# A change to a kernel

A Trainium2 kernel in raw Bass. Each change is traced through the code before it is run; then its result is given, and at the end why.

## The inputs

From the reference program:

~~~python
kernel_name = 'mk_prb_d1_jaxref_r2_8697a6'
~~~

The reference program's inputs, by name, type and shape:

~~~text
L0_attn_x: float32 [4, 1024, 1024]
L0_attn_Wq: float32 [1024, 1024]
L0_attn_bq: float32 [1024]
L0_attn_Wk: float32 [1024, 1024]
L0_attn_bk: float32 [1024]
L0_attn_Wv: float32 [1024, 1024]
L0_attn_bv: float32 [1024]
L0_attn_Wg: float32 [1024, 1024]
L0_attn_bg: float32 [1024]
L0_attn_Wo: float32 [1024, 1024]
L0_attn_bo: float32 [1024]
L0_attn_gn_w: float32 [1024]
L0_attn_gn_b: float32 [1024]
L0_attn_decay: float32 [16]
L0_ffn_weight: float32 [1024, 1024]
L0_ffn_bias: float32 [1024]
L0_ffn_x_tensor_scale: float32 []
~~~

## The kernel

This version passes the check below. Parts that the changes do not touch are left out, as marked.

~~~python
from contextlib import ExitStack
import numpy as np
import concourse.bass as bass
from concourse import mybir
F32 = mybir.dt.float32
F16 = mybir.dt.float16
BF16 = mybir.dt.bfloat16
I32 = mybir.dt.int32
ALU = mybir.AluOpType
ACT = mybir.ActivationFunctionType
AX_X = mybir.AxisListType.X
ds = bass.ds
P = 128
BATCH, SEQ, E = 4, 1024, 1024
HEADS = 16
HD = E // HEADS
PAIRS = HEADS // 2
KT = E // P
HK = KT // 2
GROUP = 512
CH = GROUP // P
GROUPS = BATCH * SEQ // GROUP
VW = HD + 1
SUB = 64
SUBS = GROUP // SUB
BLK = 16
NB = GROUP // BLK
# ... lines 28 to 33 left out
SLICES = 2 * len(MATS)
BATCHES = PAIRS // 2 + 1
# ... lines 36 to 40 left out
START, FIRST, SECOND, THIRD, MIDDLE, TAIL = range(6)
QUANTIZE = (SECOND, THIRD)
BODIES = (0, CH, CH, CH, CH * (GROUPS - 3), CH)
# ... lines 44 to 51 stand in the diff
    "gated": (1, 2, 2, 2, 2, 0), "y_ready": (1, 2, 2, 2, 2, 0),
    "xn_ready": (4, 1, 1, 1, 1, 0), "xq_ready": (1, 1, 1, 1, 1, 0),
    "xhi_ready": (8, 1, 1, 1, 1, 0), "xlo_ready": (1, 1, 1, 1, 1, 0), "xT_full": (8, 0, 0, 0, 0, 0), "xnT_ready": (8, 0, 0, 0, 0, 0),
# ... lines 55 to 67 stand in the diff
PRIMED_POOL = ("gated", "y_ready", "xlo_ready")
PRIMED_SP = ("out_stored", "xq_moved", "xqf_moved", "x_moved")
PRIMED = PRIMED_PE + PRIMED_ACT + PRIMED_DVE + PRIMED_POOL + PRIMED_SP
def at(name, phase, body, k):
    unit = 16 if name in DMA else 1
    if phase == START:
        return ((name in PRIMED) + k) * unit
    base = PER[name][START] + sum(PER[name][f] * BODIES[f] for f in range(FIRST, phase))
# ... lines 76 to 94 stand in the diff
    elif phase == TAIL:
        for i in range(CH):
            body(TAIL, i, 0, i, GROUPS)
    else:
        group = {SECOND: 1, THIRD: 2}[phase]
        with eng.Fori(0, BODIES[phase]) as i:
            body(phase, i, group % 2, i, group)
def build(nc, a):
    with ExitStack() as ctx:
        def sb(name, shape, dt=F32):
            return ctx.enter_context(nc.sbuf_tensor(name, shape, dt))
        def bank(name):
            return ctx.enter_context(nc.psum_tensor(name, [P, GROUP], F32))
        xnT = sb("xnT", [P, 2, 2, KT, GROUP], F16)
        yT = sb("yT", [P, 2, 2, PAIRS, GROUP], F16)
        wo = sb("wo", [P, 2, KT, E], F16)
        wf = sb("wf", [P, KT, E], BF16)
# ... lines 112 to 119 stand in the diff
        lam = sb("lam", [P, PAIRS])
        out_bias = sb("out_bias", [P, E])
        cols = sb("cols", [P, 7])
        maxs = sb("maxs", [P, 53])
        alls = sb("alls", [P, 53])
        found = sb("found", [P, BATCHES, 2, 7])
        back = sb("back", [P, BATCHES, 2, 7])
# ... lines 127 to 131 left out
        kT = sb("kT", [P, GROUP])
        kparts = sb("kparts", [P, 2, GROUP], F16)
        qparts = sb("qparts", [P, 2, GROUP], F16)
        v_bias = sb("v_bias", [P, E])
        qT = sb("qT", [P, 2, GROUP])
        gate = sb("gate", [P, 2, GROUP])
        kn = sb("kn", [P, CH, 2, HD])
        v1 = sb("v1", [P, CH, 4, VW])
        probs = sb("probs", [P, 2, CH, P])
        state = sb("state", [P, SUBS, VW])
        gn = sb("gn", [P, GROUP])
        work = sb("work", [P, GROUP])
# ... lines 144 to 147 left out
        xm = sb("xm", [P, GROUP])
        xq = sb("xq", [P, E], BF16)
        xhl = sb("xhl", [P, 2, E], F16)
        ftile = sb("ftile", [P, E])
# ... lines 152 to 158 stand in the diff
        x_r6, w_ts, w_r6, ffn_scale, out_scale, y_gain, y_least = (col(i) for i in range(7))
        const = {name: consts[:, first:first + n] for name, (first, n) in CONSTS.items()}
        ident, ages, causal, pos, dec_h, dec_c, left, x_ts = (const[name] for name in (
            "ident", "ages", "causal", "pos", "dec_h", "dec_c", "left", "ts"))
        bias = const["bias"].rearrange("p (n r) -> p n r", n=4)
        gnp = const["gnp"].rearrange("p (n r) -> p n r", n=2)
# ... lines 165 to 168 left out
        four = ctx.enter_context(nc.psum_tensor("four", [P, 4, GROUP], F32))
        sc = [four[:, 0], four[:, 1]]
        ao = [four[:, 2], four[:, 3]]
        s = {name: ctx.enter_context(nc.semaphore(name)) for name in PER}
        const_in = ctx.enter_context(nc.semaphore("const_in"))
        bias_in = ctx.enter_context(nc.semaphore("bias_in"))
        raw_in = [ctx.enter_context(nc.semaphore(f"raw_in{c}")) for c in range(SLICES)]
        stored = [ctx.enter_context(nc.semaphore(f"stored{c}")) for c in range(SLICES)]
        bounded = ctx.enter_context(nc.semaphore("bounded"))
        summed = ctx.enter_context(nc.semaphore("summed"))
        sums_read = ctx.enter_context(nc.semaphore("sums_read"))
        ones_set = ctx.enter_context(nc.semaphore("ones_set"))
        row_max = ctx.enter_context(nc.semaphore("row_max"))
        row_turned = ctx.enter_context(nc.semaphore("row_turned"))
        f_in = [ctx.enter_context(nc.semaphore(f"f_in{j}")) for j in range(2)]
        f_spread = ctx.enter_context(nc.semaphore("f_spread"))
        f_turned = ctx.enter_context(nc.semaphore("f_turned"))
        scales = ctx.enter_context(nc.semaphore("scales"))
        s["scale_step"] = ctx.enter_context(nc.semaphore("scale_step"))
        hi_done = ctx.enter_context(nc.semaphore("hi_done"))
        lo_done = ctx.enter_context(nc.semaphore("lo_done"))
        masked = ctx.enter_context(nc.semaphore("masked"))
        ages_scaled = ctx.enter_context(nc.semaphore("ages_scaled"))
        tables = ctx.enter_context(nc.semaphore("tables"))
        x_in = [ctx.enter_context(nc.semaphore(f"x_in{j}")) for j in range(CH)]
        xq1_kept = ctx.enter_context(nc.semaphore("xq1_kept"))
        xq1_back = ctx.enter_context(nc.semaphore("xq1_back"))
        late_in = [ctx.enter_context(nc.semaphore(f"late_in{j}")) for j in range(2)]
        late_out = [ctx.enter_context(nc.semaphore(f"late_out{j}")) for j in range(2)]
        bias_sum = ctx.enter_context(nc.semaphore("bias_sum"))
# ... lines 199 to 204 stand in the diff
        raw = wf[:].rearrange("p a b -> p (a b)").bitcast(F32), yT[:, 1].rearrange("p a b c -> p (a b c)").bitcast(F32)
        raw = [raw[c // 4][:, c % 4 * E:(c % 4 + 1) * E] for c in range(SLICES)]
        def halves(b, c):
            if b == 0 and c < 4:
                return wring[:, c].rearrange("p b k x -> p b (k x)")
            return wo[:, :, c, :]
# ... lines 211 to 216 stand in the diff
        slice_sums = ao[0][:, GROUP - SLICES:GROUP]
        xs = [xt[:], probs[:].rearrange("p a b c -> p (a b c)"), ftile[:], qT[:].rearrange("p a b -> p (a b)")]
        x_banks = [four[:, 2], four[:, 3], four[:, 0], four[:, 1], tp[0], tp[1], mm[0], mm[1]]
        late_x = [xqT[:, 0], xnT[:, 1, 0].rearrange("p k t -> p (k t)").bitcast(BF16).rearrange(
            "p (c k t) -> p c k t", c=CH, k=KT)]
        late_bufs = [xt, ftile]
        late_banks = [sc, ao]
        late_res = probs[:].rearrange("p a b c -> p (a b c)")
        def increment(bk, k):
# ... lines 226 to 228 left out
            first = CH * SUB + c % 2 * VW
            return sc[c // 2][:, first:first + VW]
        block = ctx.enter_context(nc.Block())
        def waiter(eng, phase, body):
            return lambda name, k: eng.wait_ge(s[name], at(name, phase, body, k))
        @block.sync
        def _(sp):
            for name in PRIMED_SP:
                sp.sem_inc(s[name], 16)
# ... lines 238 to 252 left out
                sp.dma_start(xs[t], a["x"][t * P:(t + 1) * P, :]).then_inc(x_in[t], 16)
            for c in range(SLICES):
# ... lines 255 to 261 stand in the diff
                def load_x(ahead):
                    first = group * GROUP + GROUP + q * P + ahead * P
                    sp.dma_start(xt[:], a["x"][ds(first, P), :]).then_inc(s["x_loaded"], 16)
                def load_f():
                    sp.dma_start(ftile[:], a["w_f"][f_rows, :]).then_inc(s["f_loaded"], 16)
                def load_f_raw(t):
                    if t > 1:
                        sp.wait_ge(s["f_max"], at("f_max", START, 0, t - 1))
# ... lines 270 to 272 left out
                def move_x_parts():
                    w("xlo_ready", 1)
                    for j in range(2):
                        sp.dma_start(xnT[:, 1 - parity, j, :, ds(q * P, P)], xhl[:, j, :], transpose=True)\
                          .then_inc(s["x_moved"], 16)
# ... lines 278 to 283 stand in the diff
                      .then_inc(s["xqf_moved"], 16)
                def load_slice(u, n):
                    w(f"mm{n % 2}_full", mm_use(u, n))
# ... lines 287 to 299 left out
                def load_residual(body):
                    sp.wait_ge(s["res_biased"], at("res_biased", TAIL, body, 0))
                    sp.dma_start(late_res, a["x"][ds((GROUPS - 1) * GROUP + body * P, P), :])\
                      .then_inc(s["res_loaded"], 16)
                def load_late(j, body):
                    sp.wait_ge(late_out[j], 16 * body)
                    sp.dma_start(late_bufs[j][:], a["out"][ds(j * GROUP + body * P, P), :]).then_inc(late_in[j], 16)
                def store_late(j):
                    w("late_ready", j + 1)
                    sp.dma_start(a["out"][ds(j * GROUP + i * P, P), :], late_bufs[j][:]).then_inc(late_out[j], 16)
# ... lines 310 to 320 left out
                if phase == TAIL:
# ... lines 322 to 330 left out
                    sp.dma_start(a["out"][rows, :], res[:]).then_inc(s["out_stored"], 16)
                    return
                if phase == FIRST:
# ... lines 334 to 373 left out
                    load_fs(F_TILES[i][1])
                    if i == 1:
# ... lines 376 to 381 stand in the diff
                w("out_stored", 0)
                sp.dma_start(res[:], a["x"][rows, :]).then_inc(s["res_loaded"], 16)
# ... lines 384 to 416 stand in the diff
                load_raw(1, c)
                store_parts(0, c)
            for phase in (FIRST, SECOND, THIRD, MIDDLE, TAIL):
                if phase == SECOND:
                    sp.wait_ge(s["xq_moved"], at("xq_moved", SECOND, 0, 0))
# ... lines 422 to 434 stand in the diff
                sp.wait_ge(late_out[j], 16 * CH)
        @block.gpsimd
        def _(pool):
            for name in PRIMED_POOL:
                pool.sem_inc(s[name], 1)
# ... lines 440 to 445 left out
            pool.wait_ge(tables, 1)
            nc.gpsimd.tensor_tensor(dmask[:], dmask[:], causal.unsqueeze(1).broadcast_to([P, HEADS, SUB]),
# ... lines 448 to 454 stand in the diff
                    nc.gpsimd.tensor_tensor(parts[:, 1], full, parts[:, 0], ALU.subtract)\
                      .then_inc(s["kq_split"], 1)
                def decay_q(u):
                    w("kq_split", 2 * u + 2)
                    factor = qfac[:, ds(q * 2 + u, 1), :].broadcast_to([P, CH, P])
                    nc.gpsimd.tensor_tensor(qT[:, u].rearrange("p (c t) -> p c t", c=CH),
# ... lines 461 to 474 stand in the diff
                def add_biases():
                    w("res_loaded", 1)
                    if phase == TAIL:
                        w("out_stored", 0)
                    nc.gpsimd.tensor_tensor(res[:], late_res if phase == TAIL else res[:], out_bias[:],
                                            ALU.add).then_inc(s["res_biased"], 1)
                def bias_v(j):
                    w("mm1_free", j + 1)
                    pool.sem_inc(pool_turn, 1)
                    out = v1[:, 2 * j:2 * j + 2, :, 0:HD]
                    rows = v_bias[:, ds(q * (2 * P), 2 * P)].rearrange("p (h d) -> p h d", d=HD)
                    nc.gpsimd.tensor_tensor(out, out, rows.unsqueeze(1).broadcast_to([P, 2, 4, HD]), ALU.add)\
                      .then_inc(s["v_ready"], 1)
# ... lines 488 to 514 stand in the diff
                act.sem_inc(s[name], 1)
            act.wait_ge(const_in, 16)
            nc.scalar.activation(kfac[:], dec_h, ACT.Exp, scale=left)
# ... lines 518 to 521 left out
            def copy_x_hi(t, j):
                w("xT_full", 2 * t + j + 1)
                nc.scalar.activation(xnT[:, 0, 0, j * HK:(j + 1) * HK, t * P:(t + 1) * P],
                                     x_banks[2 * t + j][:].rearrange("p (k t) -> p k t", k=HK),
                                     ACT.Copy).then_inc(s["xhi_ready"], 1)
            def square(b, slices):
                for c in slices:
# ... lines 529 to 534 left out
                    nc.scalar.activation(halves(b, c)[:, 0].bitcast(BF16), raw[c], ACT.Square,
                                         accum_out=maxs[:, at_slice:at_slice + 1]).then_inc(bounded, 1)
            def scale_of(b, c):
                return o_up[:, c:c + 1] if b == BATCHES - 1 else up[:, b, c // 4, c % 4:c % 4 + 1]
            def split_hi(b, slices):
                act.wait_ge(scales, b + 2 if b else slices[0] // 4 + 1)
                for c in slices:
                    nc.scalar.activation(halves(b, c)[:, 0], raw[c], ACT.Copy, scale=scale_of(b, c)).then_inc(hi_done, 1)
# ... lines 543 to 550 left out
            def body(phase, i, parity, q, group):
                w = waiter(act, phase, i)
                uses = bank_uses(phase)
                def pair(u):
                    return ds(q * 2 + u, 1)
                def evacuate(u, n):
                    use = g_use(phase, u) if n == 3 else mm_use(u, n)
# ... lines 558 to 563 left out
                    if n % 2 == 0:
                        nc.scalar.activation((kparts, None, qparts)[n][:, 0], mm[0][:], ACT.Identity,
                                             bias=bias[:, n, pair(u)], scale=down[:, n, pair(u)])
                    nc.scalar.activation(dst, mm[n % 2][:], ACT.Silu if n == 3 else ACT.Identity,
                                         bias=bias[:, n, pair(u)], scale=down[:, n, pair(u)])\
                      .then_inc(s[f"mm{n % 2}_free"], 1)
                def x_hi():
                    w("x_moved", 0)
                    w("xn_ready", 1)
                    nc.scalar.activation(xhl[:, 0], xt[:], ACT.Copy).then_inc(s["xhi_ready"], 1)
                def decay_k(u):
                    bk, use = uses[f"k{u}"]
                    w(f"t{bk}_full", use)
                    for h in range(2):
                        last = nc.scalar.activation(
                            kn[:, :, h, :], tp[bk][:].rearrange("p (c h d) -> p c h d", c=CH, h=2)[:, :, h, :],
                            ACT.Copy, scale=kfac[:, ds(q * 4 + 2 * u + h, 1)])
                    last.then_inc(s[f"t{bk}_free"], 1)
                def evacuate_v(j):
                    w("within", 0)
                    w("mm1_full", j + 1)
                    act.sem_inc(act_turn, 1)
# ... lines 586 to 590 left out
                def copy_v(u):
                    bk, use = uses[f"v{u}"]
# ... lines 593 to 598 stand in the diff
                        for h in range(2):
                            g = h * CH + c
                            last = nc.scalar.activation(
                                work[:, c * P + h * HD:c * P + (h + 1) * HD], ao[h][:, c * VW:c * VW + HD],
                                ACT.Identity, bias=gs[:, 1, g:g + 1], scale=gs[:, 4, g:g + 1])
# ... lines 604 to 636 stand in the diff
                evacuate(0, 1)
                if i:
                    affine(1, 1)
# ... lines 640 to 666 left out
        def _(dve):
            for name in PRIMED_DVE:
                dve.sem_inc(s[name], 1)
            here = {"phase": START, "body": 0, "n": 0, "scale_n": 0}
            def then(ins):
# ... lines 672 to 675 left out
                else:
                    ins.then_inc(s["step"], 1)
                    dve.wait_ge(s["step"], at("step", here["phase"], here["body"], here["n"]))
# ... lines 679 to 726 left out
            def x_lo(t, j):
                w("xhi_ready", 2 * t + j + 1)
                parts = (xnT[:, 0, i, j * HK:(j + 1) * HK, t * P:(t + 1) * P] for i in range(2))
                hi, lo = parts
                V.tensor_tensor(lo, x_banks[2 * t + j][:].rearrange("p (k t) -> p k t", k=HK), hi, ALU.subtract)\
                 .then_inc(s["xnT_ready"], 1)
# ... lines 733 to 750 left out
            def slice_scales(b, us, number):
                z, low, high = (f[:, b, us, :] for f in (found, back, up))
                count = us.stop - us.start
# ... lines 754 to 763 left out
                V.tensor_tensor(kq(bias), kq(bias), kq_high, ALU.mult).then_inc(scales, 1)
# ... lines 765 to 789 left out
            def split_lo(b, slices):
                for c in slices:
                    dve.wait_ge(hi_done, SLICES * b + c + 1)
                    scale = o_up[:, c:c + 1] if b == BATCHES - 1 else up[:, b, c // 4, c % 4:c % 4 + 1]
# ... lines 794 to 800 left out
            for j, src in enumerate((gnp[:, 0, :], gnp[:, 1, :], bias[:, 3, :], bias[:, 0, :], bias[:, 2, :])):
                last = V.tensor_reduce(maxs[:, EXTRA + j:EXTRA + j + 1], src, AX_X, ALU.max,
                                       apply_absolute_value=True)
# ... lines 804 to 810 stand in the diff
            then(V.reciprocal(x_r6, x_r6))
            for t in range(CH):
# ... lines 813 to 842 left out
            dve.wait_ge(bias_sum, 1)
            assert here["n"] == PER["step"][START], ("start", here["n"])
# ... lines 845 to 851 stand in the diff
                then(V.tensor_reduce(w_ts, f_max_turned, AX_X, ALU.max))
                then(V.tensor_scalar(w_ts, w_ts, 1.0 / (F8_MAX * F4_MAX), None, ALU.mult))
                then(V.tensor_scalar(w_r6, w_ts, F4_MAX, None, ALU.mult))
                then(V.tensor_tensor(ffn_scale, w_ts, x_ts, ALU.mult))
                then(V.reciprocal(w_r6, w_r6))
            def body(phase, i, parity, q, group):
                w = waiter(dve, phase, i)
                enter(phase, i)
                uses = bank_uses(phase)
                if phase == TAIL:
                    for j in range(2):
                        dve.wait_ge(late_in[j], 16 * (i + 1))
# ... lines 864 to 887 left out
                def states(u):
                    bk, use = uses[f"u{u}"]
# ... lines 890 to 899 left out
                    V.scalar_tensor_tensor(pair, state[:, SUBS - 1], decay, increment(bk, SUBS - 1),
                                           ALU.mult, ALU.add).then_inc(s[f"t{bk}_free"], 1)
# ... lines 902 to 988 left out
                else:
                    f_half(1)
                    emit_half(w, 1, "mm1", 5)
# ... lines 992 to 999 stand in the diff
                        then(V.tensor_copy(ls[:, 17:18], ls[:, 15:16]))
                assert here["n"] == PER["step"][phase], (phase, here["n"])
            def emit_half(w, h, bank, use, after=None):
                o = half(res, h)
                if after:
                    w(f"{after}_free", use)
                if h == 0:
                    w("res_biased", 1)
                w(f"{bank}_full", use)
                V.scalar_tensor_tensor(o, banks[bank][:], out_scale, o, ALU.mult, ALU.add)\
                 .then_inc(s[f"{bank}_free"], 1)
            def emit_linear(w, h, bank, use, after=None, after_use=None):
                o = half(res, h)
                if after:
                    w(f"{after}_free", after_use)
                w(f"{bank}_full", use)
                V.scalar_tensor_tensor(o, banks[bank][:], ffn_scale, o, ALU.mult, ALU.add)\
                 .then_inc(s[f"{bank}_free"], 1)
# ... lines 1018 to 1024 left out
        def _(pe):
            for name in PRIMED_PE:
                pe.sem_inc(s[name], 1)
            MM = nc.tensor.matmul
# ... lines 1029 to 1035 stand in the diff
            pe.wait_ge(row_max, 1)
            for j in range(NEXTRA):
                last = nc.tensor.transpose(turned[:, j * P:(j + 1) * P], spread[:, j * P:(j + 1) * P], ident)
            last.then_inc(row_turned, 1)
            for t in range(CH):
                w("xn_ready", t + 1)
                if t == 2:
                    pe.wait_ge(ones_set, 1)
# ... lines 1044 to 1050 left out
            def finish_half(w, parity, q, h, bank, use):
                w(f"{bank}_free", use - 1)
                out = banks[bank]
                y = yT[:, 1 - parity]
                n = 0
                for k in range(KT):
                    for yj, wj in ((0, 0), (0, 1), (1, 0)):
                        last = MM(out[:], y[:, yj, k, ds(q * P, P)],
                                  wo[:, wj, k, h * GROUP:(h + 1) * GROUP], start=(n == 0), stop=(n == 3 * KT - 1))
                        n += 1
                last.then_inc(s[f"{bank}_full"], 1)
# ... lines 1062 to 1067 left out
            def finish_linear(w, parity, q, h, bank, use):
                w(f"{bank}_free", use - 1)
                pe.wait_ge(s["xqf_moved"], at("xqf_moved", MIDDLE, 0, 0))
                linear(banks[bank][:], xqT[:, 1 - parity], q, h).then_inc(s[f"{bank}_full"], 1)
            def body(phase, i, parity, q, group):
                w = waiter(pe, phase, i)
                uses = bank_uses(phase)
# ... lines 1075 to 1081 stand in the diff
                def add_late(j):
                    if i:
                        w("late_ready", j - 1)
                    for h in range(2):
                        linear(late_banks[j][h], late_x[j], q, h).then_inc(s["late_full"], 1)
                if phase == TAIL:
                    pe.wait_ge(s["xq_moved"], i * 16 + at("xq_moved", TAIL, 0, 1 - CH))
                    add_late(0)
                    if i:
                        add_late(1)
# ... lines 1092 to 1098 stand in the diff
                    finish_half(w, parity, q, 0, "mm0", 1)
                    finish_half(w, parity, q, 1, "t0", 1)
                    return
                def project(u, n):
                    use = g_use(phase, u) if n == 3 else mm_use(u, n)
# ... lines 1104 to 1117 left out
                    last.then_inc(s[f"mm{n % 2}_full"], 1)
                def project_v(j):
# ... lines 1120 to 1132 left out
                    last.then_inc(s["mm1_full"], 1)
                def transpose_kv(u, which, src, evacuated):
                    bk, use = uses[f"{which}{u}"]
                    w(f"mm{evacuated}_free", mm_use(u, evacuated))
                    w(f"t{bk}_free", use - 1)
                    for c in range(CH):
                        last = nc.tensor.transpose(tp[bk][:, c * P:(c + 1) * P], src[:, c * P:(c + 1) * P], ident)
                    last.then_inc(s[f"t{bk}_full"], 1)
                def scores(u):
                    w("kq_split", 2 * u + 2)
                    w("probs_ready", u)
                    pe.sem_inc(pe_turn, 1)
                    for c in range(CH):
                        for kj, qj in ((0, 0), (0, 1), (1, 0)):
                            for par in range(2):
                                for h in range(2):
                                    r, out = slice(h * HD, (h + 1) * HD), slice(par * SUB, (par + 1) * SUB)
                                    at_t = slice(c * P + par * SUB, c * P + (par + 1) * SUB)
                                    last = MM(sc[h][out, c * SUB:(c + 1) * SUB], kparts[r, kj, at_t],
                                              qparts[r, qj, at_t], start=(kj + qj == 0), stop=(kj == 1))
                    last.then_inc(s["scores_full"], 1)
                def v_head(u, h):
# ... lines 1155 to 1164 stand in the diff
                    pe.sem_inc(pe_turn, 1)
                    for k in range(SUBS):
                        rows, c = slice(k % 2 * SUB, (k % 2 + 1) * SUB), k // 2
# ... lines 1168 to 1170 left out
                    last.then_inc(s[f"t{bk}_full"], 1)
                tokens = lambda k: slice(k % 2 * SUB, (k % 2 + 1) * SUB)
                columns = lambda k: slice(k // 2 * VW, (k // 2 + 1) * VW)
                def attend_within(u):
                    w("normed", u)
                    pe.sem_inc(pe_turn, 1)
# ... lines 1177 to 1181 left out
                def attend_earlier(u):
# ... lines 1183 to 1186 left out
                    pe.sem_inc(pe_turn, 1)
# ... lines 1188 to 1192 left out
                    last.then_inc(s["attn_full"], 1)
                pe.wait_ge(s["xnT_ready"], 2 * CH)
                pe.wait_ge(s["x_moved"], group * (CH * 2 * 16) + 16)
# ... lines 1196 to 1198 left out
                    sum_slices(0, 4, 4)
                if phase == FIRST:
# ... lines 1201 to 1212 stand in the diff
                    project_v(1)
                project(1, 0)
                scores(0)
                if phase == FIRST and i:
# ... lines 1217 to 1223 stand in the diff
                else:
                    project(0, 3)
                if phase == FIRST and i == 0:
                    pe.wait_ge(sums_read, 2)
                    sum_slices(1, 0, SLICES)
                state_increments(0)
# ... lines 1230 to 1236 stand in the diff
                    transpose_kv(1, "v", vT, 1)
                project(1, 3)
# ... lines 1239 to 1244 left out
                    return
                pe.wait_ge(s["y_ready"], group * (2 * CH) + 1)
# ... lines 1247 to 1258 stand in the diff
                if phase == MIDDLE:
                    finish_linear(w, parity, q, 1, "mm1", 6)
            run_phase(pe, FIRST, body)
# ... lines 1262 to 1264 left out
def kernel(**inputs):
# ... lines 1266 to 1306 left out
    a["parts"] = nc.dram_tensor("parts", (4, PAIRS + 2, P, 2 * KT * P), F16, kind="Internal").ap()
    a["xq1"] = nc.dram_tensor("xq1", (P, CH * KT * P), BF16, kind="Internal").ap()
# ... lines 1309 to 1312 left out
~~~

## The check

Each version is built for the chip and then run in the instruction-level simulator with its race detector on. The run must end, and the outputs must be finite and agree with the reference within bounds. A version can fail by a data race, a semaphore race, a deadlock, NaN or inf, wrong values, a read of memory that it has not written, or a refusal by the build. The simulator fills memory that was never written with NaN and refuses most reads of bytes that still belong to an earlier tile.

## Change 1, to the kernel above

~~~diff
--- before.py
+++ after.py
@@ -44,8 +44,10 @@
 PER = {
     "mm0_full": (1, 4, 5, 5, 5, 1), "mm0_free": (1, 4, 5, 5, 5, 1),
     "mm1_full": (1, 4, 5, 5, 6, 1), "mm1_free": (1, 4, 5, 5, 6, 1),
-    "t0_full": (0, 5, 4, 4, 4, 1), "t0_free": (1, 5, 4, 4, 4, 1),
-    "t1_full": (0, 3, 2, 2, 3, 1), "t1_free": (1, 3, 2, 2, 3, 1),
+    "t0_full": (-1, 5, 2, 2, 2, 1), "t0_free": (0, 5, 2, 2, 2, 1),
+    "t1_full": (0, 3, 0, 0, 1, 1), "t1_free": (1, 3, 0, 0, 1, 1),
+    "k_joined": (0, 0, 2, 2, 2, 0), "kn_ready": (0, 0, 2, 2, 2, 0),
+    "nhi_ready": (1, 0, 2, 2, 2, 0), "n_split": (1, 0, 2, 2, 2, 0), "n_joined": (1, 0, 2, 2, 2, 0), "gn_ready": (1, 0, 2, 2, 2, 0),
     "scores_full": (0, 2, 2, 2, 2, 0), "probs_ready": (1, 2, 2, 2, 2, 0),
     "v_ready": (0, 0, 2, 2, 2, 0), "kq_split": (0, 4, 4, 4, 4, 0), "qdec_ready": (0, 2, 2, 2, 2, 0),
     "attn_full": (1, 2, 2, 2, 2, 0), "gstats": (0, 2, 2, 2, 2, 0), "within": (0, 2, 2, 2, 2, 0), "normed": (1, 2, 2, 2, 2, 0),
@@ -55,13 +57,14 @@
     "f_max": (1, 2, 0, 0, 0, 0),
     "res_biased": (0, 0, 1, 1, 1, 1), "out_ready": (0, 0, 1, 1, 1, 1), "late_full": (0, 0, 0, 0, 0, 4), "late_added": (0, 0, 0, 0, 0, 4), "late_ready": (0, 0, 0, 0, 0, 2),
     "xqf_ready": (0, 0, 1, 1, 0, 0), "xqf_moved": (1, 0, 1, 1, 0, 0), "f_loaded": (0, 0, 1, 1, 0, 0),
+    "k_moved": (0, 0, 2, 2, 2, 0), "n_moved": (2, 0, 4, 4, 4, 0),
     "xq_moved": (1, 1, 1, 1, 1, 0), "x_moved": (1, 2, 2, 2, 2, 0),
     "x_loaded": (1, 1, 1, 1, 1, 0), "res_loaded": (0, 0, 1, 1, 1, 1),
     "out_stored": (1, 0, 1, 1, 1, 1),
     "w_k": (0, 2, 2, 2, 2, 0), "w_v": (0, 2, 2, 2, 2, 0), "w_q": (0, 2, 2, 2, 2, 0), "w_g": (0, 2, 2, 2, 2, 0),
     "step": (23, 82, 106, 104, 84, 0),
 }
-DMA = {"xq_moved", "xqf_moved", "f_loaded", "x_moved", "x_loaded", "res_loaded", "out_stored", "w_k", "w_v", "w_q", "w_g"}
+DMA = {"k_moved", "n_moved", "xq_moved", "xqf_moved", "f_loaded", "x_moved", "x_loaded", "res_loaded", "out_stored", "w_k", "w_v", "w_q", "w_g"}
 PRIMED_PE = ("mm0_full", "mm1_full", "attn_full")
 PRIMED_ACT = ("mm0_free", "mm1_free", "t0_free", "t1_free", "normed")
 PRIMED_DVE = ("probs_ready", "xq_ready", "f_max")
@@ -76,19 +79,24 @@
     return body * (PER[name][phase] * unit) + (base + k) * unit
 def bank_uses(phase):
     if phase == FIRST:
-        t0, t1 = ("k0", "u0", "v1", "u1", "g1"), ("v0", "k1", "g0")
+        t0, t1 = ("g1", "k0", "u0", "v1", "u1"), ("v0", "k1", "g0")
     else:
-        t0, t1 = ("k0", "u0", "u1", "g1"), ("k1", "g0")
+        t0, t1 = ("u0", "u1"), ()
     return {n: (0, i + 1) for i, n in enumerate(t0)} | {n: (1, i + 1) for i, n in enumerate(t1)}
 def g_use(phase, u):
     return mm_use(u, 3) if phase == FIRST else 3 + u
 def mm_use(u, n):
     return 2 * u + 1 + n // 2
-def run_phase(eng, phase, body):
+def n_use(phase, u):
+    return 0 if phase == FIRST else u + 1
+def run_phase(eng, phase, body, last_body=None):
     if phase == MIDDLE:
         for g in range(GROUPS - 3):
-            with eng.Fori(0, CH) as q:
+            alone = last_body and g == GROUPS - 4
+            with eng.Fori(0, CH - 1 if alone else CH) as q:
                 body(MIDDLE, q + g * CH, (g + 3) % 2, q, g + 3)
+            if alone:
+                last_body(MIDDLE, CH - 1 + g * CH, (g + 3) % 2, CH - 1, g + 3)
     elif phase == FIRST:
         for i in range(CH):
             body(FIRST, i, 0, i, 0)
@@ -112,8 +120,7 @@
         wring = sb("wring", [P, 4, 2, KT, P], F16)
         xqT = sb("xqT", [P, 2, CH, KT, P], BF16)
         consts = sb("consts", [P, NCONST])
-        ones = sb("ones", [P, P])
-        f_row = sb("f_row", [P, P])
+        nparts = sb("nparts", [P, 2, GROUP], F16)
         dmask = sb("dmask", [P, HEADS, SUB])
         qfac = sb("qfac", [P, PAIRS, P])
         kfac = sb("kfac", [P, HEADS])
@@ -152,7 +159,7 @@
         xqf = sb("xqf", [P, E], BF16)
         res = sb("res", [P, E])
         ls = sb("ls", [P, 20])
-        qs = sb("qs", [P, 5, 2 * NB])
+        qs = probs[:].rearrange("p a b c -> p (a b) c")[:, 0:5, SUB:SUB + 2 * NB]
         EXTRA, FMAX = SLICES * BATCHES, SLICES * BATCHES + 5
         col = lambda i: cols[:, i:i + 1]
         extra_max = lambda i: alls[:, EXTRA + i:EXTRA + i + 1]
@@ -199,6 +206,7 @@
         pe_turn = ctx.enter_context(nc.semaphore("pe_turn"))
         v_bias_in = ctx.enter_context(nc.semaphore("v_bias_in"))
         act_turn = ctx.enter_context(nc.semaphore("act_turn"))
+        sp_turn = ctx.enter_context(nc.semaphore("sp_turn"))
         pool_turn = ctx.enter_context(nc.semaphore("pool_turn"))
         wrap_stored = ctx.enter_context(nc.semaphore("wrap_stored"))
         v_ones = ctx.enter_context(nc.semaphore("v_ones"))
@@ -211,6 +219,9 @@
         NEXTRA = FMAX - EXTRA
         f_bufs = [ftile, res]
         vT = xqf[:].bitcast(F32)
+        once = nparts[:].rearrange("p a b -> p (a b)").bitcast(F32)
+        ones, f_row = once[:, 0:P], once[:, P:2 * P]
+        k_turned = kT[:].bitcast(F16).rearrange("p (a t) -> p a t", a=2)
         spread = gate[:].rearrange("p a b -> p (a b)")[:, 0:NEXTRA * P]
         turned = four[:, 0:2].rearrange("p b x -> p (b x)")[:, 0:NEXTRA * P]
         f_max_turned = ao[0][:, CH * VW:CH * VW + P]
@@ -255,7 +266,13 @@
                 load_raw(0, c)
             for dst, name in ((out_bias[:], "bo"), (res[:], "bf")):
                 sp.dma_start(dst, a[name]).then_inc(bias_in, 16)
-            def body(phase, i, parity, q, group):
+            def reload_late():
+                sp.wait_ge(s["mm1_full"], at("mm1_full", MIDDLE, BODIES[MIDDLE] - 1, g_use(MIDDLE, 1)))
+                sp.dma_start(late_x[1].rearrange("p c k t -> p (c k t)"), a["xq1"]).then_inc(xq1_back, 16)
+                sp.wait_ge(s["x_loaded"], at("x_loaded", TAIL, 0, 0))
+                for j in range(2):
+                    sp.dma_start(late_bufs[j][:], a["out"][j * GROUP:j * GROUP + P, :]).then_inc(late_in[j], 16)
+            def body(phase, i, parity, q, group, last=False):
                 w = waiter(sp, phase, i)
                 rows = ds(group * GROUP - GROUP + q * P, P) if phase != FIRST else None
                 f_rows = ds(q * (2 * P) + (phase - SECOND) * P, P) if phase in QUANTIZE else None
@@ -278,6 +295,16 @@
                 def move_x():
                     sp.dma_start(xqT[:, 1 - parity, ds(q, 1)].rearrange("p a k t -> p (a k) t"), xq[:],
                                  transpose=True).then_inc(s["xq_moved"], 16)
+                def move_k(u):
+                    w("kq_split", 2 * u + 1)
+                    sp.sem_inc(sp_turn, 1)
+                    sp.dma_start(k_turned.rearrange("p a (c x) -> p (a c) x", x=P),
+                                 kparts[:].rearrange("p a t -> p (a t)"), transpose=True).then_inc(s["k_moved"], 16)
+                def move_n(u):
+                    w("n_split", n_use(phase, u))
+                    for j in range(2):
+                        sp.dma_start(yT[:, parity, j, ds(q * 2 + u, 1), :].rearrange("p a (c t) -> p (a c) t", t=P),
+                                     nparts[:, j], transpose=True).then_inc(s["n_moved"], 16)
                 def move_f():
                     w("xqf_ready", 1)
                     sp.dma_start(wf[:, :, f_rows], xqf[:], transpose=True)\
@@ -376,6 +403,8 @@
                         sp.wait_ge(stored[5], 16)
                         sp.dma_start(a["parts"][1, PAIRS + 1], a["parts"][1, 1]).then_inc(wrap_stored, 16)
                         sp.dma_start(v_bias[:], a["bv"]).then_inc(v_bias_in, 16)
+                    if i == CH - 1:
+                        move_n(1)
                     return
                 if phase in QUANTIZE:
                     sp.wait_ge(s["f_max"], at("f_max", SECOND, 0, 0))
@@ -384,33 +413,43 @@
                 if phase in QUANTIZE:
                     load_f()
                     load_slice(0, 0)
+                    move_k(0)
                     load_slice(0, 2)
                     load_gates()
                     move_x_parts()
                     w("xq_ready", 1)
                     load_x(1)
                     load_slice(1, 0)
+                    move_k(1)
                     load_v(0)
                     load_slice(1, 2)
                     load_v(1)
+                    move_n(0)
                     move_f()
                     move_x()
                     w("out_ready", 1)
                     sp.dma_start(a["out"][rows, :], res[:]).then_inc(s["out_stored"], 16)
+                    move_n(1)
                     return
                 load_slice(0, 0)
+                move_k(0)
                 load_slice(0, 2)
                 load_gates()
                 move_x_parts()
                 w("xq_ready", 1)
                 load_x(1)
                 load_slice(1, 0)
+                move_k(1)
                 load_v(0)
                 load_slice(1, 2)
                 load_v(1)
+                if last:
+                    reload_late()
+                move_n(0)
                 w("out_ready", 1)
                 sp.dma_start(a["out"][rows, :], res[:]).then_inc(s["out_stored"], 16)
                 move_x()
+                move_n(1)
             sp.wait_ge(s["xT_full"], at("xT_full", START, 0, 2))
             sp.dma_start(xt[:], a["x"][GROUP:GROUP + P, :]).then_inc(s["x_loaded"], 16)
             for c in range(4):
@@ -422,13 +461,7 @@
                     sp.dma_start(a["xq1"], xqT[:, 1].rearrange("p c k t -> p (c k t)")).then_inc(xq1_kept, 16)
                 if phase == THIRD:
                     sp.wait_ge(xq1_kept, 16)
-                if phase == TAIL:
-                    sp.wait_ge(s["attn_full"], at("attn_full", TAIL, 0, 0))
-                    sp.dma_start(late_x[1].rearrange("p c k t -> p (c k t)"), a["xq1"]).then_inc(xq1_back, 16)
-                    sp.wait_ge(s["x_loaded"], at("x_loaded", TAIL, 0, 0))
-                    for j in range(2):
-                        sp.dma_start(late_bufs[j][:], a["out"][j * GROUP:j * GROUP + P, :]).then_inc(late_in[j], 16)
-                run_phase(sp, phase, body)
+                run_phase(sp, phase, body, lambda *at_body: body(*at_body, last=True))
             for name in ("out_stored", "w_k", "w_v", "w_q", "w_g"):
                 sp.wait_ge(s[name], at(name, TAIL, CH, 0))
             for j in range(2):
@@ -448,7 +481,7 @@
                                     ALU.mult).then_inc(masked, 1)
             pool.wait_ge(bias_in, 16 * 2)
             nc.gpsimd.tensor_tensor(out_bias[:], out_bias[:], res[:], ALU.add).then_inc(bias_sum, 1)
-            def body(phase, i, parity, q, group):
+            def body(phase, i, parity, q, group, last=False):
                 w = waiter(pool, phase, i)
                 def split(n, full, parts):
                     w("mm0_free", n)
@@ -461,14 +494,41 @@
                                             qT[:, u].rearrange("p (c t) -> p c t", c=CH), factor,
                                             ALU.mult).then_inc(s["qdec_ready"], 1)
                 def gate_y(u):
-                    bk, use = bank_uses(phase)[f"g{u}"]
-                    w(f"t{bk}_free", use)
+                    if turns_n(u):
+                        w("gn_ready", n_use(phase, u))
+                    elif u:
+                        w("t0_free", PER["t0_free"][FIRST] + bank_uses(FIRST)["g1"][1])
+                    else:
+                        w("t1_free", bank_uses(FIRST)["g0"][1])
                     w("mm1_free", g_use(phase, u))
+                    if phase != FIRST:
+                        pool.sem_inc(pool_turn, 1)
                     hi, lo = (yT[:, parity, j, ds(q * 2 + u, 1), :].rearrange("p a t -> p (a t)") for j in range(2))
                     nc.gpsimd.tensor_tensor(hi, gn[:], gate[:, u], ALU.mult)
                     nc.gpsimd.tensor_tensor(gate[:, u], gn[:], gate[:, u], ALU.mult).then_inc(s["gated"], 1)
                     w("gated", u + 1)
+                    if phase != FIRST:
+                        pool.sem_inc(pool_turn, 1)
                     nc.gpsimd.tensor_tensor(lo, gate[:, u], hi, ALU.subtract).then_inc(s["y_ready"], 1)
+                def turns_n(u):
+                    return phase != FIRST or (i == CH - 1 and u == 1)
+                def split_n(u):
+                    w("nhi_ready", n_use(phase, u))
+                    nc.gpsimd.tensor_tensor(nparts[:, 1], work[:], nparts[:, 0], ALU.subtract).then_inc(s["n_split"], 1)
+                def join_n(u):
+                    w("n_moved", 2 * n_use(phase, u))
+                    pool.sem_inc(pool_turn, 1)
+                    hi, lo = (yT[:, parity, j, ds(q * 2 + u, 1), :].rearrange("p a t -> p (a t)") for j in range(2))
+                    nc.gpsimd.tensor_tensor(gn[:], hi, lo, ALU.add).then_inc(s["n_joined"], 1)
+                def join_k(u):
+                    w("t0_full", u)
+                    w("k_moved", u + 1)
+                    nc.gpsimd.tensor_tensor(kn[:].rearrange("p c h d -> p (c h d)"), k_turned[:, 0], k_turned[:, 1],
+                                            ALU.add).then_inc(s["k_joined"], 1)
+                def split_next_k():
+                    w("mm0_free", PER["mm0_free"][phase] + 1)
+                    nc.gpsimd.tensor_tensor(kparts[:, 1], kT[:], kparts[:, 0], ALU.subtract)\
+                      .then_inc(s["kq_split"], 1)
                 def x_lo():
                     w("xhi_ready", 1)
                     nc.gpsimd.tensor_tensor(xhl[:, 1], xt[:], xhl[:, 0], ALU.subtract).then_inc(s["xlo_ready"], 1)
@@ -488,27 +548,47 @@
                 if phase == TAIL:
                     add_biases()
                     return
-                split(1, kT[:], kparts)
-                if phase != FIRST:
-                    bias_v(0)
+                if phase == FIRST:
+                    split(1, kT[:], kparts)
+                    split(2, qT[:, 0], qparts)
+                    decay_q(0)
+                    x_lo()
+                    split(3, kT[:], kparts)
+                    split(4, qT[:, 1], qparts)
+                    decay_q(1)
+                    gate_y(0)
+                    if i == CH - 1:
+                        split_n(1)
+                        split_next_k()
+                        join_n(1)
+                    gate_y(1)
+                    return
+                bias_v(0)
                 split(2, qT[:, 0], qparts)
+                join_k(0)
+                bias_v(1)
                 decay_q(0)
                 x_lo()
-                if phase != FIRST:
-                    bias_v(1)
                 split(3, kT[:], kparts)
                 if phase == MIDDLE:
                     add_biases()
+                join_k(1)
                 split(4, qT[:, 1], qparts)
                 decay_q(1)
                 if phase in QUANTIZE:
                     add_biases()
+                split_n(0)
+                join_n(0)
                 gate_y(0)
+                split_n(1)
+                if not last:
+                    split_next_k()
+                join_n(1)
                 gate_y(1)
             for phase in (FIRST, SECOND, THIRD, MIDDLE, TAIL):
                 if phase == SECOND:
                     pool.wait_ge(v_bias_in, 16)
-                run_phase(pool, phase, body)
+                run_phase(pool, phase, body, lambda *at_body: body(*at_body, last=True))
         @block.scalar
         def _(act):
             for name in PRIMED_ACT:
@@ -593,6 +673,20 @@
                     w(f"t{bk}_full", use)
                     nc.scalar.activation(v1[:, :, 0:2, 0:HD], tp[bk][:].rearrange("p (c h d) -> p c h d", c=CH, h=2),
                                          ACT.Copy).then_inc(s[f"t{bk}_free"], 1)
+                def scale_k(u):
+                    w("k_joined", u + 1)
+                    for h in range(2):
+                        last = nc.scalar.activation(kn[:, :, h, :], kn[:, :, h, :], ACT.Copy,
+                                                    scale=kfac[:, ds(q * 4 + 2 * u + h, 1)])
+                    last.then_inc(s["kn_ready"], 1)
+                def n_hi(u):
+                    w("normed", u + 1)
+                    nc.scalar.activation(nparts[:, 0], work[:], ACT.Copy).then_inc(s["nhi_ready"], 1)
+                def affine_n(u, back=0):
+                    w("n_joined", n_use(phase, u - 2 * back))
+                    at_pair = ds(q * 2 + 1 + u - 2 * back, 1)
+                    nc.scalar.activation(gn[:], gn[:], ACT.Identity, bias=gnp[:, 1, at_pair],
+                                         scale=gnp[:, 0, at_pair]).then_inc(s["gn_ready"], 1)
                 def normalize(u):
                     w("gstats", u + 1)
                     for c in range(CH):
@@ -604,33 +698,37 @@
                     last.then_inc(s["normed"], 1)
                 def affine(u, back=0):
                     bk, use = bank_uses(phase)[f"g{u}"]
-                    w(f"t{bk}_full", 0 if back else use)
+                    w(f"t{bk}_full", use)
                     w("gated", u - 2 * back)
                     at_pair = ds(q * 2 + 1 + u - 2 * back, 1)
                     nc.scalar.activation(gn[:], tp[bk][:],
                                          ACT.Identity, bias=gnp[:, 1, at_pair], scale=gnp[:, 0, at_pair])\
                       .then_inc(s[f"t{bk}_free"], 1)
                 if phase == TAIL:
-                    affine(1, 1)
+                    affine_n(1, 1)
                     return
                 if phase == FIRST:
                     first_group(evacuate, affine, x_hi, copy_v, decay_k, normalize, i)
+                    if i == CH - 1:
+                        n_hi(1)
                     return
                 evacuate(0, 0)
                 evacuate_v(0)
-                affine(1, 1)
                 x_hi()
                 evacuate(0, 2)
-                decay_k(0)
+                affine_n(1, 1)
                 evacuate_v(1)
+                scale_k(0)
                 evacuate(1, 0)
                 evacuate(0, 3)
-                decay_k(1)
+                scale_k(1)
                 evacuate(1, 2)
                 normalize(0)
+                n_hi(0)
                 evacuate(1, 3)
-                affine(0)
+                affine_n(0)
                 normalize(1)
+                n_hi(1)
             def first_group(evacuate, affine, x_hi, copy_v, decay_k, normalize, i):
                 hi = lambda *slices: split_hi(i + 1, slices)
                 evacuate(0, 0)
@@ -804,7 +902,7 @@
             then(last)
             V.tensor_copy(spread.rearrange("p (j x) -> p j x", x=P),
                           maxs[:, EXTRA:FMAX].unsqueeze(2).broadcast_to([P, NEXTRA, P])).then_inc(row_max, 1)
-            V.memset(ones[:], 1.0).then_inc(ones_set, 1)
+            V.memset(ones, 1.0).then_inc(ones_set, 1)
             V.memset(state[:], 0.0)
             then(V.memset(v1[:], 1.0))
             then(V.tensor_scalar(x_r6, x_ts, F4_MAX, None, ALU.mult))
@@ -845,7 +943,7 @@
             def spread_f_max():
                 dve.wait_ge(s["f_max"], at("f_max", SECOND, 0, 0))
                 in_scales(lambda: then(V.tensor_reduce(w_ts, maxs[:, FMAX:FMAX + KT], AX_X, ALU.max)))
-                V.tensor_copy(f_row[:], w_ts.broadcast_to([P, P])).then_inc(f_spread, 1)
+                V.tensor_copy(f_row, w_ts.broadcast_to([P, P])).then_inc(f_spread, 1)
             def weight_scales():
                 dve.wait_ge(f_turned, 1)
                 dve.wait_ge(summed, BATCHES + 1)
@@ -992,8 +1090,8 @@
                     emit_done(w, "mm1_free", 5)
                 group_norm(1)
                 if phase == MIDDLE:
-                    emit_half(w, 1, "t1", 3)
-                    emit_linear(w, 1, "mm1", 6, "t1", 3)
+                    emit_half(w, 1, "t1", 1)
+                    emit_linear(w, 1, "mm1", 6, "t1", 1)
                     emit_done(w, "mm1_free", 6)
                 if phase == MIDDLE and parity == 0:
                     for _ in range(2):
@@ -1029,7 +1127,7 @@
             def sum_slices(b, first, count):
                 pe.wait_ge(bounded, SLICES * b + first + count)
                 at_batch = slice(SLICES * b + first, SLICES * b + first + count)
-                MM(slice_sums[:, first:first + count], ones[:], maxs[:, at_batch], start=True, stop=True)\
+                MM(slice_sums[:, first:first + count], ones, maxs[:, at_batch], start=True, stop=True)\
                     .then_inc(summed, 1)
             pe.wait_ge(const_in, 16)
             w = waiter(pe, START, 0)
@@ -1075,7 +1173,7 @@
                 def transpose_g(u, back=0):
                     bk, use = uses[f"g{u}"]
                     w("normed", u + 1 - 2 * back)
-                    w(f"t{bk}_free", -1 if back else use - 1)
+                    w(f"t{bk}_free", use - 1)
                     for c in range(CH):
                         last = nc.tensor.transpose(tp[bk][:, c * P:(c + 1) * P], work[:, c * P:(c + 1) * P], ident)
                     last.then_inc(s[f"t{bk}_full"], 1)
@@ -1092,7 +1190,6 @@
                     finish_linear(w, parity, q, 0, "mm1", 1)
                     finish_linear(w, parity, q, 1, "t1", 1)
                     if i == 0:
-                        transpose_g(1, 1)
                         pe.wait_ge(xq1_back, 16)
                         add_late(1)
                         pe.wait_ge(s["y_ready"], at("y_ready", TAIL, 0, 0))
@@ -1155,10 +1252,12 @@
                     return h if phase == FIRST else 2 * u + h
                 def state_increments(u):
                     bk, use = uses[f"u{u}"]
-                    for which in ("kv" if phase == FIRST else "k"):
-                        b, n = uses[f"{which}{u}"]
-                        w(f"t{b}_free", n)
-                    if phase != FIRST:
+                    if phase == FIRST:
+                        for which in "kv":
+                            b, n = uses[f"{which}{u}"]
+                            w(f"t{b}_free", n)
+                    else:
+                        w("kn_ready", u + 1)
                         w("v_ready", 2)
                     w(f"t{bk}_free", use - 1)
                     w("probs_ready", u + 1)
@@ -1201,12 +1300,12 @@
                     project(0, 1)
                 else:
                     project_v(0)
-                if phase != FIRST or i:
+                if phase == FIRST and i:
                     transpose_g(1, 1)
                 project(0, 2)
                 if phase == FIRST:
                     transpose_kv(0, "v", vT, 1)
-                transpose_kv(0, "k", kT, 0)
+                    transpose_kv(0, "k", kT[:], 0)
                 if phase == FIRST:
                     project(0, 3)
                 else:
@@ -1217,7 +1316,7 @@
                     w("normed", 0)
                     if i == CH - 1:
                         pe.wait_ge(f_spread, 1)
-                        nc.tensor.transpose(f_max_turned, f_row[:], ident).then_inc(f_turned, 1)
+                        nc.tensor.transpose(f_max_turned, f_row, ident).then_inc(f_turned, 1)
                     sum_slices(i + 1, 0, SLICES)
                 if phase == FIRST:
                     project(1, 1)
@@ -1230,7 +1329,8 @@
                 if phase == FIRST:
                     pe.wait_ge(sums_read, i + 3)
                 attend_within(0)
-                transpose_kv(1, "k", kT, 0)
+                if phase == FIRST:
+                    transpose_kv(1, "k", kT[:], 0)
                 project(1, 2)
                 attend_earlier(0)
                 if phase == FIRST:
@@ -1247,12 +1347,11 @@
                 if phase == SECOND:
                     pe.wait_ge(lo_done, SLICES * BATCHES)
                 finish_half(w, parity, q, 0, "mm0", 5)
-                transpose_g(0)
                 state_increments(1)
                 attend_within(1)
                 if phase == MIDDLE:
                     finish_linear(w, parity, q, 0, "mm1", 5)
-                    finish_half(w, parity, q, 1, "t1", 3)
+                    finish_half(w, parity, q, 1, "t1", 1)
                 else:
                     finish_half(w, parity, q, 1, "mm1", 5)
                 attend_earlier(1)
~~~

### Trace

**Step 1, the hunks in order.**
- `PER`: t0 and t1 counts change. `k_joined`, `kn_ready`, `nhi_ready`, `n_split`, `n_joined`, `gn_ready`, `k_moved` and `n_moved` are added, the last two also in `DMA`.
- `bank_uses`, `n_use`, `run_phase`: g1 is the first t0 use in FIRST; later phases keep only u0, u1. The last MIDDLE body can be peeled.
- Buffers: `ones` and `f_row` move into new `nparts`, `qs` into `probs` columns 64..127, `k_turned` over `kT`. Semaphore `sp_turn` is added.
- SP: `reload_late`, `move_k`, `move_n`; the TAIL reload moves into the last MIDDLE body.
- Pool: `split_n`, `join_n`, `join_k`, `split_next_k`, new order.
- ACT: `scale_k`, `n_hi`, `affine_n`, new order.
- DVE: `ones`, `f_row` as views; t1 use 1 in the emits.
- PE: k and g transposes only in FIRST; `state_increments` waits `kn_ready`.

**Step 2, t0 and t1 counts.** FIRST body 0 skips g1, so t0 gets 4+5+5+5 = 19 uses. The formula gives -1+20 = 19 for `t0_full`. `t0_free` is primed 1, plus 19 frees = 20, against 0+20. k0 in body 0 waits `t0_free` 0+1 = 1, the primed value. t1 takes three uses per FIRST body, 12 in all, then none until `finish_half(..., "t1", 1)`, which waits `t1_free` at 13 = 1+12. MIDDLE emits t1 use 1 and `emit_linear` waits its free. These agree. In `gate_y(1)`, FIRST body i, for i below 3, waits 5i+5+1 = 5i+6; the frees after body i are 5i+5 and the next affine makes 5i+6.

**Step 3, n counts.** FIRST body 3 gives one each: `nhi_ready` 1, `n_split` 1, `n_moved` 32, `n_joined` 1. The waits there use `n_use` 0, giving bases 1, 1, 32. SECOND body 0: `affine_n(1, 1)` waits `n_joined` at 1 and raises `gn_ready` to 1, which the FIRST `gate_y(1)` waits. Body 0 pair 0 waits `n_moved` 32+32 = 64, pair 1 waits 96. Could pair 1's increments fill pair 0's count? `move_n(1)` waits `n_split` 2, and Pool issues that only after `join_n(0)`, so no.

**Step 4, `kq_split`.** FIRST makes 16, plus `split_next_k` = 17, SECOND's first. Each later body makes splits 2, 3, 4 and the next body's 1; the peeled last body omits it. `split_next_k` waits `mm0_free` `PER`+1, the next body's `evacuate(0, 0)`. ACT reaches that after `n_hi(1)` without needing `gate_y(1)`. SP has issued `move_n(1)` by then, since `split_n(1)` precedes. No cycle here.

**Step 5, `kT` and `kparts` reuse.** `move_k` waits `kq_split`, after the Pool read of `kT`; that Pool instruction also waited for ACT's hi part. `evacuate(1, 0)` overwrites both only after `scale_k(0)`, whose `w("k_joined", u + 1)` follows `k_moved`. `join_k(1)` overwrites `kn` after `w("t0_full", u)`: u = 1 is u0's completion. Body 0 of SECOND waits 19, FIRST's last u1. Shapes: source [128, 1024] f16, destination [128, 8, 128]; the four hi and four lo blocks match `kn`'s 512 columns.

**Step 6, `nparts`, `work`, `gn`.** `n_hi(1)` overwrites `nparts[:, 0]` after `affine_n(0)`, which waits `n_joined`, hence the finished moves. The next `n_hi(0)` follows `affine_n(1, 1)`. `normalize(1)` likewise comes after `split_n(0)` has read `work`. `n_hi` waits `normed` although it is on ACT too. `join_n(1)` follows `gate_y(0)` on Pool, which waits `gated` after its reads of `gn`.

**Step 7, `ones` and `f_row`.** Both lie in bytes 0..1023 of `nparts`, which `n_hi(1)` of FIRST body 3 overwrites. Their last readers are the `f_row` transpose and `sum_slices(4, 0, 8)` of that body, ahead of `attend_within(1)` on PE. The Trainium skill, on TensorE, states matmuls complete in program order; `normed` 2 comes after `attn_full` 2 through `gstats`. The printed waits order the overwrite.

**Step 8, `yT` as DMA target.** Does `move_n(0)` of a new group overwrite rows still read by the previous group's last `finish_half`? It follows `normed` 1 of this body, thus this body's attention, later on PE. In SECOND, `yT[:, 1]` also held `raw`; `split_lo` on DVE is hidden, but its later batches belong to FIRST bodies, before DVE's `gstats`. `join_n` reads the staging before `gate_y` overwrites it.

**Step 9, `x_hi` and `evacuate(0, 2)` now before `affine_n(1, 1)`.** Pool waits in the previous `gate_y(1)` meanwhile, so `split(2)` and scores(0) come after `x_hi`, hence after DVE's `xn_ready`. Could DVE want scores first? In the before version `x_hi` already stood ahead of `evacuate(0, 2)` on ACT, which scores(0) needs, so DVE already had to normalise x first. For `evacuate(0, 2)`, SP's `move_k(0)` waits only for split 1, made before `join_n(1)`.

**Step 10, `move_k(1)` behind `xq_ready` 1.** Pool's `join_k(1)` and `split(4)`, hence scores(1), now wait on it. If DVE quantised x after asking for scores(1), this would hang. DVE's order is in left-out lines, so nothing printed shows a cycle. `x_lo` and `split(3)` come before `join_k(1)`, so `xlo_ready` is available. `t0_full` 1 needs only state increments of pair 0.

**Step 11, the reload.** BODIES[MIDDLE] is 20, so the wait is for body 19, mm1 use 4, gate projection of pair 1, the last reader of `xnT[:, 1]` with parity 1. `xt`: `xq_ready` and `xlo_ready` were waited earlier, then `x_loaded`. `late_in` starts at 16 for TAIL body 0. ACT's TAIL `affine_n` supplies the last `gn_ready`; its number of TAIL calls is left out.

**Step 12, `qs` in `probs`.** 64 columns from 64 on, five of eight rows. dmask and the scores are 64 wide, so columns 0..63 suffice for probabilities; the PE read lines are left out. `late_res` overwrites `probs` in TAIL after SP has passed `xq_ready` and `n_split`, so quantisation and attention are over. In START, `probs` holds x rows, but `xq_ready` counts only its primed 1 there, so no quantised x is finished.

**Step 13, legality and space.** Transposes are f16 or bf16, 128 partitions, SBUF targets, all issued on SP; the Trainium skill's DMA section asks for 2-byte dtypes and one transposing stream. Pool touches no PSUM. SBUF per partition: +2048, -512-512-1280, a shrink.

**Step 14, weighing.** No printed line fails. The riskiest new access is the DMA over `kT`, closed by `w("k_joined", u + 1)` before the next evacuation. Hidden DVE order (steps 10, 12) leaves the remaining doubt, a hang or a race. The forecast is that the version will pass.

Verdict before the run: it passes the check (chance of passing: 73 in 100).

### Result

The version failed with a data race.

~~~text
PsumBankConflict: PSUM bank conflict (core 0): PE WRITE(four) and the earlier Activation READ(four) both use PSUM bank 6, partitions 0-31, and nothing orders them: the earlier instruction is Activation instruction #1330 and engine PE is only synchronized with Activation instructions through #1322.
Prior Instruction I-5181 : ACT Activation out=[dt.float32@work_set+384:[[512, 128], [1, 64]]] in=[dt.float32@four_set+1219:[[2048, 128], [1, 64]], dt.float32@gs_set+11:[[56, 128], [1, 1]], dt.float32@gs_set+35:[[56, 128], [1, 1]], 0] func=ActivationFunctionType.Identity 
Current Instruction I-17238 :  PE Matmult wait:S[xq1_back]>=16 out=[dt.float32@four_set+1024:[[2048, 128], [1, 512]]] in=[dt.bfloat16@wf_set:[[8192, 128], [1, 512]], dt.bfloat16@xnT_set+8192:[[16384, 128], [1, 128]]] start_tensor_calc=True stop_tensor_calc=False tile_size=(128, 128) tile_position=(0, 0) 
~~~

## Trying a fix

The message sets a TensorE write at `four` element 1024, which is `four[:, 2]` or `ao[0]`, against an earlier ScalarE read at 1219 = 1024 + 3 * 65. That read is `normalize` with h = 0, c = 3: its output is at `work` + 384 and its `gs` columns are 11 and 35. The writer is the `add_late(1)` of TAIL body 0, just after its wait on `xq1_back`. In the earlier code `transpose_g(1, 1)` stood before it and waited `w("normed", 0)`, thus for the last `normalize(1)`. The change removed that call and its wait. `xq1_back` now follows only `mm1_full` and loads, not that normalisation. A repair has to restore the wait on TensorE before `add_late(1)`. Later bodies follow in queue order, and `add_late(0)` writes `sc`, so no other printed place needs it.

~~~diff
--- before.py
+++ after.py
@@ -1191,4 +1191,5 @@
                     finish_linear(w, parity, q, 1, "t1", 1)
                     if i == 0:
+                        w("normed", 0)
                         pe.wait_ge(xq1_back, 16)
                         add_late(1)
~~~

At TAIL body 0 the wait is for 1 + 2 * 32 = 65, and the primed 1 plus two normalisations in each of 32 bodies gives exactly 65, so both banks of `ao` have been read. Those normalisations need only attention that TensorE has already issued, so no cycle arises, and no count or buffer changes. The remaining risk is a second fault later in TAIL, where `affine_n` and the last `gate_y(1)` run beside hidden DVE lines. A pass is likely. Chance of passing: 86 in 100.

The patched version passed the check.

The run confirms that the removed wait was the fault and that no second one stood behind it; it was not run on a chip. The patch cures it. "follows only `mm1_full` and loads" is false: SP also passed `kq_split` and `xq_ready`, though neither follows that normalisation. "need only attention" is false too: `normalize` also waits for `gstats`, raised in left-out lines, and on ACT `normalize(1)` stands behind `affine_n(0)`, which needs Pool and a DMA from SP. The absence of a cycle was thus not shown by the printed lines alone; the run showed it.

## Why change 1 failed

The deciding rule, in the message and the Trainium skill's PSUM page, is that two engines on one bank and quadrant must be ordered. Before the change that order came from a transpose's wait that also covered the matmuls queued after it. `normed` is raised by the last Activation of `normalize`, and ScalarE is strict FIFO. A chip can be harmed: overlap raises `PSUM_COLLISION`, and an early write replaces unread attention.

The trace in hindsight. After step 1, no step visited the TAIL hunk that drops `transpose_g(1, 1)` before `pe.wait_ge(xq1_back, 16)`. Step 1 reduced it to "k and g transposes only in FIRST". Step 11 followed the SP side of the reload but not its consumer, `add_late(1)`, nor the banks that this writes. It was assumed that a transpose replaced by a DMA takes nothing but itself away.

The waits of the removed call are printed, and so are `late_banks = [sc, ao]` and `normalize`'s reads of `ao[h]`. Looking for another PE wait on ACT's last `normalize` before `add_late(1)` finds none: the `y_ready` wait, which does depend on it through Pool, stands after `add_late(1)`.

Step 14's "No printed line fails" is therefore false, hidden DVE order was not where the fault lay, and its riskiest access, `kT`, was the wrong one. The patched version leaves that access as it was and passes.

Two arguments were weaker than written, though neither caused the failure. Step 4's "SP has issued `move_n(1)` by then" does not follow: `n_split` only permits that issue, and SP must first pass its own earlier waits, such as `out_ready`. Step 7 speaks of printed waits, yet the link it uses from `attn_full` to `gstats` stands in left-out lines.

To carry over. When an instruction is removed from an engine's queue, list the waits it carried. Then test whether each later access on that queue, here a PE write to PSUM, is still ordered, directly or through other waits, against the conflicting accesses of the other engines.
